# A change to a kernel

A Trainium2 kernel in raw Bass. Each change is traced through the code before it is run; then its result is given, and at the end why.

## The inputs

The reference program's inputs, by name, type and shape:

~~~text
x: float32 [4, 1024, 256]
ctx_1024: float32 [4, 64, 256]
mask_BxS2_bf0: bool [4, 64]
L0_attn_scaling: float32 [64]
L0_attn_qkv_w: float32 [1536, 256]
L0_attn_qkv_b: float32 [1536]
L0_attn_o_w: float32 [256, 1024]
L0_attn_o_b: float32 [256]
L0_xattn_Wq: float32 [256, 256]
L0_xattn_bq: float32 [256]
L0_xattn_Wkv: float32 [256, 512]
L0_xattn_bkv: float32 [512]
L0_xattn_Wout: float32 [256, 256]
L0_xattn_bout: float32 [256]
L0_ffn_signatures_raw: float32 [64, 256]
L0_ffn_knot_values: float32 [8]
L0_ffn_temperature: float32 [1]
L0_ffn_compress_w1: float32 [256, 64]
L0_ffn_compress_b1: float32 [64]
L0_ffn_compress_w2: float32 [64, 2]
L0_ffn_compress_b2: float32 [2]
L0_ffn_spline_w1: float32 [64, 2, 16]
L0_ffn_spline_b1: float32 [64, 16]
L0_ffn_spline_w2: float32 [64, 16, 1]
L0_ffn_spline_b2: float32 [64, 1]
L0_ffn_directions: float32 [64, 256]
L0_ffn_norm_gamma: float32 [256]
L0_ffn_norm_beta: float32 [256]
L0_ffn_output_scale: float32 [1]
~~~

## The kernel

This version passes the check below. Parts that the changes do not touch are left out, as marked.

~~~python
from contextlib import ExitStack
import concourse.bass as bass
from concourse import mybir
F32 = mybir.dt.float32
F32R = mybir.dt.float32r
U8 = mybir.dt.uint8
ALU = mybir.AluOpType
ACT = mybir.ActivationFunctionType
AX = mybir.AxisListType
P = 128
B, S, D = 4, 1024, 256
H, HD, KV = 16, 64, 4
CH = 512
NT = CH // P
CHUNKS = B * S // CH
PER_BATCH = S // CH
KC = D // P
KT = S // P
PAIRS = H // 2
UNITS = CHUNKS * PAIRS
SC = 64
XH = 16
XHD = D // XH
HB = P // XHD
CL, TPC = 8, 8
TILES = CL * TPC
GRID, COMP, KNOTS = 16, 64, 8
SMALL = 4 * GRID + 2
EPS = 1e-5
R_SOFTPLUS_0 = 1.442695041
EARLY, LATE = "early", "late"
PE, ACTE, DVE, POOL, SP = "tensor", "scalar", "vector", "gpsimd", "sync"
COLUMNS = [("q_bias", PAIRS), ("k_bias", KV // 2), ("bq2", KC), ("bk2", KC), ("scaling", 1), ("cb1", 1)]
ROWS = [("v_bias", KV * HD), ("o_bias", D), ("bout2", D), ("gamma", D), ("beta", D), ("cb2", 2), ("knots", KNOTS),
        ("temperature", 1), ("out_scale", 1)]
ROWS_N = sum(n for _, n in ROWS)
INPUTS = [
# ... lines 38 to 58 left out
class Queues:
    def __init__(self, nc, ctx):
        self.nc, self.ctx = nc, ctx
        self.semaphores, self.count = {}, {}
        self.queue = {e: [] for e in (PE, ACTE, DVE, POOL, SP)}
        self.waited = {e: {} for e in self.queue}
    def put(self, engine, stage, instruction, *tokens, dma=False):
        waits = []
        for token in tokens:
            if token is None:
                continue
            name, value = token
            if self.waited[engine].get(name, 0) < value:
                self.waited[engine][name] = value
                waits.append((name, value))
        token = None
        if stage is not None:
            if stage not in self.count:
                self.semaphores[stage] = self.ctx.enter_context(self.nc.semaphore(stage))
                self.count[stage] = 0
            self.count[stage] += 16 if dma else 1
            token = (stage, self.count[stage])
        self.queue[engine].append((waits, instruction, stage, 16 if dma else 1))
        return token
    def play(self, engine, eng):
        for waits, instruction, stage, by in self.queue[engine]:
            for name, value in waits:
                eng.wait_ge(self.semaphores[name], value)
            done = instruction(eng)
            if stage is not None:
                done.then_inc(self.semaphores[stage], by)
class Ring:
    def __init__(self, buffers):
        self.buffers, self.at = buffers, -1
        self.readers = [[] for _ in buffers]
    def take(self):
        self.at = (self.at + 1) % len(self.buffers)
        readers, self.readers[self.at] = self.readers[self.at], None
        assert readers is not None, "a buffer is taken before its readers are known"
        return self.at, self.buffers[self.at], readers
    def free(self, at, *tokens):
        self.readers[at] = list(tokens)
def build(nc, ins, out):
    with ExitStack() as ctx:
        q = Queues(nc, ctx)
        put = q.put
        pool_done = [None]
        def pool(stage, instruction, *tokens):
            pool_done[0] = put(POOL, stage, instruction, *tokens, pool_done[0])
            return pool_done[0]
        def sb(name, shape, dtype=F32):
            return ctx.enter_context(nc.sbuf_tensor(name, shape, dtype))
        def bank(name, banks=1):
            return ctx.enter_context(nc.psum_tensor(name, [P, banks * 512], F32))
# ... lines 113 to 122 left out
        def views(name, parts):
            tile, at, found = sb(name, [P, sum(n for _, n in parts)]), 0, []
            for _, n in parts:
                found.append(tile[:, at:at + n])
                at += n
            return tile, found
        columns, (q_bias, k_bias, bq2, bk2, scaling_column, cb1) = views("columns_sb", COLUMNS)
        rows_sb, (v_bias, o_bias, bout2, gamma, beta, cb2, knots, temperature, out_scale) = views("rows_sb", ROWS)
        minus_half = sb("minus_half", [P, NT])
        wq_hl = sb("wq_hl", [P, 2, KC, H * HD], F32R)
        wk_hl = sb("wk_hl", [P, 2, KC, KV * HD], F32R)
        wv_hl = sb("wv_hl", [P, 2, KC, KV * HD], F32R)
        wo = sb("wo", [P, PAIRS, D])
        x_in = sb("x_in", [P, NT, D])
        xT = Ring([sb(f"xT{i}", [P, 2, KC, CH], F32R) for i in range(3)])
        k_high = sb("k_high", [P, KV, S], F32R)
        k_low = sb("k_low", [P, KV, S], F32R)
        v_all = sb("v_all", [P, KT, KV * HD])
        q_hl = [sb(f"q_hl{i}", [P, 2, CH], F32R) for i in range(3)]
        q_max = [sb(f"q_max{i}", [P, 2, CH], F32R) for i in range(2)]
# ... lines 143 to 149 left out
        wout2 = sb("wout2", [P, KC, D])
        k2T = sb("k2T", [P, KC, B * SC])
        k2_block = sb("k2_block", [P, KC, HB, SC])
        v2_block = sb("v2_block", [P, B, XH // 2, 2, XHD])
        mask_add = sb("mask_add", [P, B * SC])
        route_w = sb("route_w", [P, KC, CL + TILES])
        cw1 = sb("cw1_sb", [P, KC, COMP])
        cw2 = sb("cw2_sb", [COMP, 2])
        table = sb("table", [TILES, SMALL + D])
        knot_step = sb("knot_step", [P, KNOTS - 1])
        inv_temp = sb("inv_temp", [P, 1])
        stats = sb("stats", [P, NT, 6])
        moments = sb("moments", [P, NT, 2])
        rstd = sb("rstd", [P, 2, NT])
        buf_a = sb("buf_a", [P, NT, D])
        buf_b = sb("buf_b", [P, NT, D])
        buf_c = sb("buf_c", [P, KC, CH])
        buf_d = sb("buf_d", [P, KC * CH])
        weights = Ring([sb(f"weights{i}", [P, CH]) for i in range(2)])
        row_stat = sb("row_stat", [P, 3, HB])
        p2T = sb("p2T", [P, 4, CH // 2])
        hT = p2T[0:COMP, 0:2, :].rearrange("p a b -> p (a b)")
        pickT = p2T[0:TILES, 2:4, :].rearrange("p a b -> p (a b)")
        route = sb("route", [P, NT, CL + TILES])
        comp = sb("comp", [P, 3, NT, 2])
        small = sb("small", [P, NT, SMALL])
        words = NT * CL * 8
        part = lambda n, size: buf_c[:, :, :].rearrange("p a b -> p (a b)")[:, n * words:n * words + size]
        gate = part(0, words).rearrange("p (k i c) -> p k i c", k=8, i=NT)
        intervals = part(1, words).rearrange("p (n k) -> p n k", k=KNOTS)
        picked_by = part(2, words).rearrange("p (i c t) -> p i c t", i=NT, c=CL)
        hidden = part(3, 2 * NT * GRID).rearrange("p (a i n) -> p a i n", a=2, i=NT)
        mag = sb("mag", [P, NT])
        def exp_set():
            put(ACTE, None, lambda e: e.preload_act_table_set("natural_log_exp_and_others"))
        exp_set()
        loads = {}
        def load(name, dst, src, *tokens):
            loads[name] = put(SP, f"load_{name}", lambda e: e.dma_start(dst, src), *tokens, dma=True)
            return loads[name]
        load("consts", consts[:, :], ins["consts"])
        def load_x(t, *tokens):
            rows = ins["x"][t * CH:(t + 1) * CH, :].rearrange("(i p) d -> p i d", p=P)
            return load("x_in", x_in[:, :, :], rows, *tokens)
        load_x(0)
        staged = heads_out[:, :, :].rearrange("p a b -> p (a b)")[:, 0:KC * (H + 2 * KV) * HD]
        staged = staged.rearrange("p (c n) -> p c n", c=KC)
        load("qkv_w", staged, ins["qkv_wT"].rearrange("(c p) n -> p c n", p=P))
        load("columns", columns[:, :], ins["columns"])
        load("setup_rows", buf_b[:, 2:4, :].rearrange("p a b -> p (a b)")[:, 0:D + HD], ins["setup_rows"].broadcast_to([P, D + HD]))
        bv2 = buf_b[:, 2, :]
        load("rows", rows_sb[:, :], ins["rows"].broadcast_to([P, ROWS_N]))
        ones_set = put(DVE, "setup_v", lambda e: e.memset(ones[:, :], 1.0))
        def fill(view, value):
            return pool("fills", lambda e: e.memset(view, value))
        half_set = fill(minus_half[:, :], -0.5)
        for i in range(2):
            fill(q_max[i][HD:P, :, :].bitcast(F32), 0.0)
            fill(minus_max[i][:, :, :], 0.0)
        fill(k_low[HD:P, :, :].bitcast(F32), 0.0)
        fill(k_low[HD:HD + 1, :, :].bitcast(F32), 1.0)
        filled = fill(v2_block[:, :, :, :, :], 0.0)
        def soft(k):
            return buf_c[:, :, :].rearrange("p a b -> p (a b)")[:, k * (HD + 1):(k + 1) * (HD + 1)]
        def vector(instruction, *tokens):
            return put(DVE, "softplus", instruction, *tokens)
        scaling, minus, least, e_, u_, log_u, u1 = [soft(k) for k in range(7)]
        g = vector(lambda e: e.tensor_copy(scaling[:, 0:HD], buf_b[:, 3, 0:HD]), loads["setup_rows"])
        g2 = vector(lambda e: e.tensor_copy(scaling[:, HD:HD + 1], scaling_column), loads["columns"])
        g = vector(lambda e: e.tensor_scalar(minus, scaling, -1.0, None, ALU.mult), g, g2)
        g = vector(lambda e: e.tensor_tensor(least, minus, scaling, ALU.min), g)
        g = put(ACTE, "softplus_exp", lambda e: e.activation(e_, least, ACT.Exp), g)
        g = vector(lambda e: e.tensor_scalar(u_, e_, 1.0, None, ALU.add), g)
        logged = put(ACTE, "softplus_ln", lambda e: e.activation(log_u, u_, ACT.Ln), g)
        rounded = vector(lambda e: e.tensor_scalar(u1, u_, -1.0, None, ALU.add), g)
        g = vector(lambda e: e.tensor_scalar(minus, u1, 1e-30, None, ALU.max), rounded)
        g = vector(lambda e: e.reciprocal(least, minus), g)
        g = vector(lambda e: e.tensor_tensor(minus, least, e_, ALU.mult), g)
        g = vector(lambda e: e.tensor_tensor(minus, minus, log_u, ALU.mult), g, logged)
        g = vector(lambda e: e.tensor_scalar(least, u1, 0.0, None, ALU.is_equal), g)
        g = vector(lambda e: e.tensor_tensor(least, least, e_, ALU.mult), g)
        g = vector(lambda e: e.tensor_tensor(minus, minus, least, ALU.add), g)
        g = vector(lambda e: e.scalar_tensor_tensor(
            out=least, in0=scaling, scalar=0.0, in1=minus, op0=ALU.max, op1=ALU.add), g)
        q_scale = minus
        scaled = vector(lambda e: e.tensor_scalar(q_scale, least, R_SOFTPLUS_0 / HD ** 0.5, None, ALU.mult), g)
        q_scaled = vector(lambda e: e.tensor_scalar(
            q_bias[:, :], q_bias[:, :], q_scale[:, HD:HD + 1], None, ALU.mult), scaled, loads["columns"])
        for c in range(KC):
            wq_scaled = staged[:, c, 0:H * HD].rearrange("p (h d) -> p h d", d=HD)
            q_weights = vector(lambda e, w=wq_scaled: e.tensor_tensor(
                w, w, q_scale[:, 0:HD].unsqueeze(1).broadcast_to([P, H, HD]), ALU.mult), scaled, loads["qkv_w"])
        split = {}
        for name, dst, at in (("q", wq_hl, 0), ("k", wk_hl, H * HD), ("v", wv_hl, (H + KV) * HD)):
            n = dst.shape[3]
            src = staged[:, :, at:at + n]
            high = put(DVE, "weights_high", lambda e, d=dst, s=src: e.tensor_copy(d[:, 0], s), loads["qkv_w"], q_weights)
            split[name] = put(DVE, "weights_low", lambda e, d=dst, s=src: e.tensor_tensor(
                d[:, 1], s, d[:, 0].bitcast(F32), ALU.subtract), high)
        norm_done = [None]
        def layer_norm(src, dst, *ready):
            tokens = []
            for i in range(NT):
                tokens.append(put(DVE, "bn_stats", lambda e, i=i: e.bn_stats(stats[:, i, :], src[:, i, :]),
                                  *ready, norm_done[0]))
            for i in range(NT):
                last = put(DVE, "bn_aggr", lambda e, i=i: e.bn_aggr(moments[:, i, :], stats[:, i, :]),
                           tokens[i], norm_done[0])
            add = pool("var_eps", lambda e: e.tensor_scalar(
                rstd[:, 0, :], moments[:, :, 1], EPS, None, ALU.add), last)
            root = pool("rstd", lambda e: e.tensor_tensor(
                rstd[:, 1, :], rstd[:, 0, :], minus_half[:, :], ALU.pow), add, half_set)
            yield LATE
            for i in range(NT):
                norm_done[0] = put(DVE, "normed", lambda e, i=i: e.tensor_scalar(
                    dst[:, i, :], src[:, i, :], moments[:, i, 0:1], rstd[:, 1, i:i + 1],
                    ALU.subtract, ALU.mult), root)
        def transposes(src, c, *ready):
            at, ps, free = misc.take()
            for i in range(NT):
                done = put(PE, "x_transposed" if i == NT - 1 else None, lambda e, i=i: e.transpose(
                    ps[:, i * P:(i + 1) * P], src[:, i, c * P:(c + 1) * P], ident), *ready, *free, loads["consts"])
            return at, ps, done
        x_ready, x_slot = {}, {}
        x_in_loaded = [loads["x_in"]]
        xT_readers = {}
        def prep(t):
            yield LATE
            yield from layer_norm(x_in, x_in, x_in_loaded[0])
            yield EARLY
            slot, buf, free = xT.take()
            x_slot[t] = (slot, buf)
            xT_readers[t] = []
            for c in range(KC):
                at, ps, done = transposes(x_in, c, norm_done[0])
                yield LATE
                high = put(ACTE, "xT_high", lambda e, ps=ps, c=c: e.activation(buf[:, 0, c, :], ps[:, :], ACT.Copy), done, *free)
                low = put(DVE, "xT_low", lambda e, ps=ps, c=c: e.tensor_tensor(
                    buf[:, 1, c, :], ps[:, :], buf[:, 0, c, :].bitcast(F32), ALU.subtract), done, high, *free)
                misc.free(at, low)
                if c < KC - 1:
                    yield EARLY
            x_ready[t] = low
            if t + 1 < CHUNKS:
                x_in_loaded[0] = load_x(t + 1, done)
        def three_products(ps_out, lhs, rhs, stage, *ready):
            terms = [(a, b, c) for c in range(KC) for a, b in ((0, 0), (0, 1), (1, 0))]
            for n, (a, b, c) in enumerate(terms):
                token = put(PE, stage if n == len(terms) - 1 else None, lambda e, a=a, b=b, c=c, n=n: e.matmul(
                    ps_out, lhs(a, c), rhs(b, c), start=n == 0, stop=n == len(terms) - 1), *ready)
            return token
        k_ready, v_ready = {}, {}
        k_read, v_read = {}, {}
        def project_k(b, half, c):
            t = b * PER_BATCH + c
            _, buf = x_slot[t]
            at, ps, free = misc.take()
            done = three_products(ps[:, :], lambda a, kc: wk_hl[:, a, kc, half * P:(half + 1) * P],
                                  lambda a, kc: buf[:, a, kc, :], "k_projected", *free, x_ready[t], split["k"])
            xT_readers[t].append(done)
            yield LATE
            cols = slice(c * CH, (c + 1) * CH)
            for head in range(2):
                g = 2 * half + head
                rows = slice(head * HD, (head + 1) * HD)
                for copy in range(2):
                    high = put(ACTE, "k_high", lambda e, g=g, r=rows, o=copy * HD: e.activation(
                        k_high[o:o + HD, g, cols], ps[r, :], ACT.Identity, bias=k_bias[r, half:half + 1]),
                        done, k_read.get(g), loads["columns"])
                low = put(DVE, "k_low", lambda e, g=g, r=rows: e.scalar_tensor_tensor(
                    out=k_low[0:HD, g, cols], in0=ps[r, :], scalar=k_bias[r, half:half + 1],
                    in1=k_high[r, g, cols].bitcast(F32), op0=ALU.add, op1=ALU.subtract), high)
                k_ready[b, g, c] = low
            misc.free(at, low)
        def project_v(b, half, c):
            t = b * PER_BATCH + c
            _, buf = x_slot[t]
            at, ps, free = misc.take()
            n = KV // 2 * HD
            for i in range(NT):
                done = three_products(
                    ps[:, i * n:(i + 1) * n], lambda a, kc, i=i: buf[:, a, kc, i * P:(i + 1) * P],
                    lambda a, kc: wv_hl[:, a, kc, half * n:(half + 1) * n], "v_projected", *free,
                    x_ready[t], split["v"])
            xT_readers[t].append(done)
            yield LATE
            token = put(DVE, "v_all", lambda e: e.tensor_tensor(
                v_all[:, c * NT:(c + 1) * NT, half * n:(half + 1) * n],
                ps[:, :].rearrange("p (i n) -> p i n", i=NT),
                v_bias[:, half * n:(half + 1) * n].unsqueeze(1).broadcast_to([P, NT, n]), ALU.add),
                done, loads["rows"], v_read.get(half))
            misc.free(at, token)
            v_ready[b, half, c] = token
        q_hl_ready, q_max_ready = {}, {}
        pass2_done, max_taken, shift_done = {}, {}, {}
# ... lines 345 to 350 left out
        def project_q(u):
            t, p = divmod(u, PAIRS)
            slot, buf = x_slot[t]
            dst = q_hl[u % 3]
            at, ps, free = misc.take()
            done = three_products(ps[:, :], lambda a, kc: wq_hl[:, a, kc, p * P:(p + 1) * P],
                                  lambda a, kc: buf[:, a, kc, :], "q_projected", *free, x_ready[t], split["q"])
            xT_readers[t].append(done)
            if p == PAIRS - 1:
# ... lines 360 to 362 left out
            for head in range(2):
                rows, other = slice(head * HD, (head + 1) * HD), slice((1 - head) * HD, (2 - head) * HD)
                high = put(ACTE, "q_high", lambda e, r=rows, h=head: e.activation(
                    dst[r, h, :], ps[r, :], ACT.Identity, bias=q_bias[r, p:p + 1]), done, q_scaled, old)
                low = put(DVE, "q_low", lambda e, r=rows, o=other, h=head: e.scalar_tensor_tensor(
                    out=dst[o, h, :], in0=ps[r, :], scalar=q_bias[r, p:p + 1], in1=dst[r, h, :].bitcast(F32),
# ... lines 369 to 476 left out
        def tail(t):
# ... lines 478 to 658 left out
            cal = [None]
            def calibrate(src, dst, *ready):
                flat = lambda k: gate[:, k].rearrange("p a b -> p (a b)")
                g = put(DVE, "gate", lambda e: e.tensor_scalar(
# ... lines 663 to 686 left out
            def picked(_):
                return picked_by[:, :, :, :].rearrange("p a b c -> p (a b) c")[:, :, 0:KNOTS - 1]
# ... lines 689 to 699 left out
            comp_ready = put(DVE, "tanh", lambda e: e.tensor_scalar(comp[:, 0], comp[:, 2], -2.0, 1.0, ALU.mult, ALU.add), z)
            def first_max(src, dst, ready):
                top = mag[:, :]
                g = put(DVE, "pick", lambda e: e.tensor_reduce(top, src, AX.X, ALU.max), ready)
                g = put(DVE, "pick", lambda e: e.tensor_tensor(
                    src, src, top.unsqueeze(2).broadcast_to([P, NT, CL]), ALU.is_equal), g)
                g = put(DVE, "pick", lambda e: e.tensor_tensor(
                    src, src, rank_row.unsqueeze(1).broadcast_to([P, NT, CL]), ALU.mult), g)
                g = put(DVE, "pick", lambda e: e.tensor_reduce(top, src, AX.X, ALU.max), g)
                return put(DVE, "pick", lambda e: e.tensor_tensor(
                    dst, src, top.unsqueeze(2).broadcast_to([P, NT, CL]), ALU.is_equal), g)
            yield from clusters
            cluster = first_max(gate[:, 3], gate[:, 4], cal[0])
            tiles = route[:, :, CL:].rearrange("p i (c t) -> p i c t", c=CL)
            g = put(DVE, "pick", lambda e: e.tensor_tensor(
                picked_by[:, :, :, :], tiles, gate[:, 4].unsqueeze(3).broadcast_to([P, NT, CL, TPC]), ALU.mult), cluster)
            g = put(DVE, "pick", lambda e: e.tensor_reduce(
                gate[:, 5], picked_by[:, :, :, :].rearrange("p i c t -> p i t c"), AX.X, ALU.add), g)
            yield LATE
            yield from calibrate(gate[:, 5], gate[:, 6], g)
            local = first_max(gate[:, 6], gate[:, 7], cal[0])
            g = put(DVE, "pick", lambda e: e.tensor_tensor(
                picked_by[:, :, :, :], gate[:, 4].unsqueeze(3).broadcast_to([P, NT, CL, TPC]),
                gate[:, 7].unsqueeze(2).broadcast_to([P, NT, CL, TPC]), ALU.mult), local)
            tail_free["route"] = g
            yield EARLY
            at, ps, free = misc.take()
            for i in range(NT):
                done = put(PE, "pickT" if i == NT - 1 else None, lambda e, i=i, ps=ps: e.transpose(
                    ps[0:TILES, i * P:(i + 1) * P], picked_by[:, i, :, :].rearrange("p c t -> p (c t)"), ident), *free, g)
            picks_read = done
            yield LATE
            pk = put(ACTE, "pickT_done", lambda e, ps=ps: e.activation(pickT, ps[0:TILES, :], ACT.Copy), done, tail_free["p2T"])
            misc.free(at, pk)
            yield EARLY
            directions = buf_d[:, :].rearrange("p (i d) -> p i d", i=NT)
            for i in range(NT):
# ... lines 737 to 742 left out
                yield LATE
                a1 = put(ACTE, "small", lambda e, i=i, ps=ps: e.activation(small[:, i, :], ps[:, 0:SMALL], ACT.Copy),
                         done, tail_free.get("small"))
                a2 = put(ACTE, "directions", lambda e, i=i, ps=ps: e.activation(
                    directions[:, i, :], ps[:, SMALL:SMALL + D], ACT.Copy), done, d_free)
                misc.free(at, a1, a2)
                yield EARLY if i < NT - 1 else LATE
            h0, h1 = hidden[:, 0], hidden[:, 1]
            by = lambda k: comp[:, 0, :, k:k + 1].broadcast_to([P, NT, GRID])
            g = put(DVE, "spline", lambda e: e.tensor_tensor(h0, small[:, :, 0:GRID], by(0), ALU.mult), a1, comp_ready)
            g2 = put(DVE, "spline", lambda e: e.tensor_tensor(h1, small[:, :, GRID:2 * GRID], by(1), ALU.mult), a1)
            g = put(DVE, "spline", lambda e: e.tensor_tensor(h0, h0, h1, ALU.add), g2)
            g = put(DVE, "spline", lambda e: e.tensor_tensor(h0, h0, small[:, :, 2 * GRID:3 * GRID], ALU.add), g)
            g = put(DVE, "spline", lambda e: e.scalar_tensor_tensor(
                out=h1, in0=h0, scalar=0.0, in1=small[:, :, 3 * GRID:4 * GRID], op0=ALU.max, op1=ALU.mult), g)
            g = put(DVE, "spline", lambda e: e.tensor_reduce(mag[:, :], h1, AX.X, ALU.add), g)
            g = put(DVE, "spline", lambda e: e.tensor_tensor(mag[:, :], mag[:, :], small[:, :, 4 * GRID], ALU.add), g)
            g = put(DVE, "spline", lambda e: e.tensor_scalar(mag[:, :], mag[:, :], out_scale[:, 0:1], None, ALU.mult),
                    g, loads["rows"])
            tail_free["small"] = tail_free["comp"] = g
            tail_free["c"] = [g, picks_read]
            for i in range(NT):
                y = put(DVE, "y", lambda e, i=i: e.scalar_tensor_tensor(
                    out=buf_b[:, i, :], in0=directions[:, i, :], scalar=mag[:, i:i + 1], in1=buf_b[:, i, :],
                    op0=ALU.mult, op1=ALU.add), g, a2)
            tail_free["d"] = y
            yield LATE
            yield from layer_norm(buf_b, buf_b, y)
            z = pool("gamma", lambda e: e.tensor_tensor(
                buf_b[:, :, :], buf_b[:, :, :], gamma[:, :].unsqueeze(1).broadcast_to([P, NT, D]), ALU.mult),
                norm_done[0], loads["rows"])
            z = pool("beta", lambda e: e.tensor_tensor(
                buf_b[:, :, :], buf_b[:, :, :], beta[:, :].unsqueeze(1).broadcast_to([P, NT, D]), ALU.add), z, loads["rows"])
            z = pool("x3", lambda e: e.tensor_tensor(buf_b[:, :, :], buf_b[:, :, :], buf_a[:, :, :], ALU.add), z)
            tail_free["a"] = z
            stored[t] = put(SP, "store", lambda e: e.dma_start(
                out[rows, :].rearrange("(i p) d -> p i d", p=P), buf_b[:, :, :]), z, dma=True)
        def run(generator):
            for _ in generator:
                pass
        run(prep(0))
        load("wo", wo[:, :, :], ins["o_wT"].rearrange("(j p) n -> p j n", p=P))
        run(prep(1))
        for half in range(2):
            for c in range(PER_BATCH):
                run(project_k(0, half, c))
                run(project_v(0, half, c))
        def setup_tail():
            nonlocal k2_ready, v2_ready, mask_ready, bq2_ready, route_w_ready, temp_ready
            load("wq2", wq2[:, :, :], ins["Wq"].rearrange("(c p) n -> p c n", p=P))
            load("wout2", wout2[:, :, :], ins["Wout"].rearrange("(c p) n -> p c n", p=P))
            wkv = buf_a[:, :, :].rearrange("p a b -> p (a b)").rearrange("p (c n) -> p c n", c=KC)
            load("wkv", wkv, ins["Wkv"].rearrange("(c p) n -> p c n", p=P))
            ctxT = buf_b[:, 0:2, :]
            load("ctxT", ctxT, ins["ctxT"].rearrange("(c p) n -> p c n", p=P))
            mask_words = buf_b[:, 3, HD:2 * HD].bitcast(mybir.dt.uint32)
            mask_u8 = buf_b[:, 3, HD:2 * HD].bitcast(U8)
            load("mask", mask_words, ins["mask"].broadcast_to([P, B * SC // 4]))
            load("sig", buf_c[:, :, 0:TILES], ins["sigT"].rearrange("(c p) n -> p c n", p=P))
            load("cw1", cw1[:, :, :], ins["cw1"].rearrange("(c p) n -> p c n", p=P))
            load("cw2", cw2[:, :], ins["cw2"])
            pad = fill(table[:, :], 0.0)
            parts = (("sw1", 0, 2 * GRID), ("sb1", 2 * GRID, GRID), ("sw2", 3 * GRID, GRID), ("sb2", 4 * GRID, 1),
                     ("directions", SMALL, D))
            for name, at, n in parts:
                table_ready.append(load(name, table[:, at:at + n], ins[name], pad))
            yield LATE
            yield LATE
            bq2_ready = put(DVE, "setup_v", lambda e: e.tensor_scalar(
                bq2[:, :], bq2[:, :], XHD ** -0.5, None, ALU.mult), loads["columns"])
            m = put(DVE, "setup_v", lambda e: e.tensor_copy(mask_add[:, :], mask_u8), loads["mask"])
            mask_ready = put(DVE, "setup_v", lambda e: e.tensor_scalar(
                mask_add[:, :], mask_add[:, :], -3e38, 3.0, ALU.mult, ALU.mult), m)
            yield EARLY
            for m_ in range(KC):
                at, ps, free = misc.take()
                for c in range(KC):
                    done = put(PE, "k2" if c else None, lambda e, m=m_, c=c, ps=ps: e.matmul(
                        ps[:, 0:B * SC], wkv[:, c, m * P:(m + 1) * P], ctxT[:, c, :], start=c == 0, stop=c == 1),
                        *free, loads["wkv"], loads["ctxT"])
                yield LATE
                k2_ready = put(ACTE, "k2T", lambda e, m=m_, ps=ps: e.activation(
                    k2T[:, m, :], ps[:, 0:B * SC], ACT.Identity, bias=bk2[:, m:m + 1]), done, loads["columns"])
                misc.free(at, k2_ready)
                yield EARLY
            for b in range(B):
                at, ps, free = misc.take()
                for hh in range(2):
                    for c in range(KC):
                        done = put(PE, "v2" if c else None, lambda e, b=b, c=c, hh=hh, ps=ps: e.matmul(
                            ps[hh * SC:(hh + 1) * SC, 0:D], ctxT[:, c, b * SC:(b + 1) * SC],
                            wkv[:, c, D:2 * D], start=c == 0, stop=c == 1), *free)
                tail_free["a"] = done
                yield LATE
                for hh in range(2):
                    r = slice(hh * SC, (hh + 1) * SC)
                    v2_ready = put(DVE, "v2_block", lambda e, b=b, hh=hh, r=r, ps=ps: e.tensor_tensor(
                        v2_block[r, b, :, hh, :], ps[r, 0:D].rearrange("p (j a n) -> p j a n", a=2, n=XHD)[:, :, hh, :],
                        bv2[r, :].rearrange("p (j a n) -> p j a n", a=2, n=XHD)[:, :, hh, :], ALU.add),
                        done, loads["setup_rows"], filled)
                misc.free(at, v2_ready)
                yield EARLY if b < B - 1 else LATE
            raw = buf_c[:, :, 0:TILES]
            tern, diff = buf_c[:, :, TILES:2 * TILES], buf_c[:, :, 2 * TILES:3 * TILES]
            g = put(DVE, "sigs", lambda e: e.tensor_scalar(diff, raw, -0.3, None, ALU.is_lt), loads["sig"])
            g2 = put(DVE, "sigs", lambda e: e.tensor_scalar(tern, raw, 0.3, None, ALU.is_gt), loads["sig"])
            g = put(DVE, "sigs", lambda e: e.tensor_tensor(tern, tern, diff, ALU.subtract), g2)
            g = put(DVE, "sigs", lambda e: e.tensor_tensor(diff, tern, raw, ALU.subtract), g)
            sig = route_w[:, :, CL:]
            g = put(DVE, "sigs", lambda e: e.tensor_tensor(sig, raw, diff, ALU.add), g)
            by_tile = sig.rearrange("p k (c t) -> p k t c", c=CL)
            total, negative = buf_c[:, :, 192:192 + CL], buf_c[:, :, 208:208 + CL]
            g = put(DVE, "sigs", lambda e: e.tensor_tensor(total, by_tile[:, :, 0, :], by_tile[:, :, 1, :], ALU.add), g)
            for i in range(2, TPC):
                g = put(DVE, "sigs", lambda e, i=i: e.tensor_tensor(total, total, by_tile[:, :, i, :], ALU.add), g)
            yield LATE
            g = put(DVE, "sigs", lambda e: e.tensor_scalar(negative, total, 0.0, None, ALU.is_lt), g)
            g = put(DVE, "sigs", lambda e: e.tensor_scalar(total, total, 0.0, None, ALU.is_gt), g)
            route_w_ready = put(DVE, "sigs", lambda e: e.tensor_tensor(
                route_w[:, :, 0:CL], total, negative, ALU.subtract), g)
            tail_free["c"] = [route_w_ready]
            g = put(DVE, "setup_v", lambda e: e.tensor_scalar(inv_temp[:, :], temperature, 1e-6, None, ALU.add), loads["rows"])
            g = put(DVE, "setup_v", lambda e: e.reciprocal(mag[:, 0:1], inv_temp[:, :]), g)
            g = put(DVE, "setup_v", lambda e: e.tensor_scalar(inv_temp[:, :], mag[:, 0:1], -1.0, None, ALU.mult), g)
            temp_ready = put(DVE, "setup_v", lambda e: e.tensor_tensor(
                knot_step[:, :], knots[:, 1:KNOTS], knots[:, 0:KNOTS - 1], ALU.subtract), g, loads["rows"])
        k2_ready = v2_ready = mask_ready = bq2_ready = route_w_ready = temp_ready = None
        table_ready = []
        Q_AHEAD, MAX_AHEAD, SHIFT_AHEAD, PV_BEHIND, FINISH_BEHIND = 14, 11, 4, 2, 4
        background = [setup_tail()]
        extra = {}
        def at_step(step, piece):
            extra.setdefault(step, []).append(piece)
        period = PAIRS * KT
        for b in range(B):
            start = b * PER_BATCH * period
            if b + 1 < B:
                at_step(start + 2 * KT, ("prep", 2 * b + 2))
                at_step(start + 6 * KT, ("prep", 2 * b + 3))
                last = start + (PER_BATCH - 1) * period
                for half in range(2):
                    for c in range(PER_BATCH):
                        at_step(last + (4 * half + 4) * KT + 1 + 2 * c, ("k", b + 1, half, c))
                        at_step(last + (4 * half + 5) * KT + 2 + 2 * c, ("v", b + 1, half, c))
        for t in range(CHUNKS):
            at_step((t + 1) * period + FINISH_BEHIND + 1, ("tail", t))
        units, preps = [], []
        wanted = {}
        def go_on(generators, at, phase):
            if at >= len(generators) or wanted.get(generators[at], EARLY) != phase:
                return False
            wanted[generators[at]] = next(generators[at], None)
            return True
        for step in range(-Q_AHEAD, UNITS * KT + FINISH_BEHIND + 2):
            def unit_at(offset):
                u, r = divmod(step + offset, KT)
                return (u, r) if 0 <= u < UNITS else (None, r)
            u, r = unit_at(Q_AHEAD)
            if u is not None and r == 0:
                units.append(project_q(u))
            u, r = unit_at(SHIFT_AHEAD)
            if u is not None and r == 0:
                units.append(shift_rows(u))
            u, r = unit_at(-(KT - 1) - FINISH_BEHIND)
            if u is not None and r == 0:
                units.append(finish(u))
            for what, *rest in extra.get(step, []):
                if what == "tail":
                    background.append(tail(*rest))
                else:
                    preps.append({"k": project_k, "v": project_v, "prep": prep}[what](*rest))
            u, i = unit_at(MAX_AHEAD)
            if u is not None:
                take_max(u, i)
            for at in range(len(units)):
# ... lines 918 to 920 left out
            u, kt = unit_at(-PV_BEHIND)
            if u is not None:
                attend(u, kt)
            for at in range(len(units)):
# ... lines 925 to 927 left out
            u, kt = unit_at(0)
            if u is not None:
                score_keys(u, kt)
            for generators in (units, preps, background):
                generators[:] = [g for g in generators if wanted.get(g, EARLY) is not None]
        for generators in (preps, background):
            for generator in generators:
                run(generator)
        last_store = stored[CHUNKS - 1]
        block = ctx.enter_context(nc.Block())
        @block.tensor
        def _(eng):
            q.play(PE, eng)
        @block.scalar
        def _(eng):
            q.play(ACTE, eng)
        @block.vector
        def _(eng):
            q.play(DVE, eng)
        @block.gpsimd
        def _(eng):
            q.play(POOL, eng)
        @block.sync
        def _(eng):
            q.play(SP, eng)
            eng.wait_ge(q.semaphores[last_store[0]], last_store[1])
def kernel(**inputs):
# ... lines 955 to 964 left out
    arrays = {
# ... lines 966 to 968 left out
        "columns": np.concatenate([
            qkv_b[0:H * HD].reshape(PAIRS, P).T, qkv_b[H * HD:(H + KV) * HD].reshape(KV // 2, P).T,
            a["L0_xattn_bq"].reshape(KC, P).T, a["L0_xattn_bkv"][0:D].reshape(KC, P).T,
            np.tile(a["L0_attn_scaling"], 2).reshape(P, 1), np.tile(a["L0_ffn_compress_b1"], 2).reshape(P, 1)], axis=1),
# ... lines 973 to 993 left out
    in_map, ins = {}, {}
    for name, shape in INPUTS:
# ... lines 996 to 998 left out
        ins[name] = nc.dram_tensor(f"in_{name}", shape, mybir.dt.from_np(array.dtype), kind="ExternalInput").ap()
    out = nc.dram_tensor("out_x", (B * S, D), F32, kind="ExternalOutput").ap()
# ... lines 1001 to 1004 left out
~~~

## The check

Each version is built for the chip and then run in the instruction-level simulator with its race detector on. The run must end, and the outputs must be finite and agree with the reference within bounds. A version can fail by a data race, a semaphore race, a deadlock, NaN or inf, wrong values, a read of memory that it has not written, or a refusal by the build. The simulator fills memory that was never written with NaN and refuses most reads of bytes that still belong to an earlier tile. The race detector takes semaphore waits and drains, with what follows from them, as order. Queue order serves between TensorE's matmuls and transposes, except in the row-tile case below; on another engine it does not order a compute instruction's write after an earlier compute instruction's read, whatever the distance. It also counts as data races, when nothing orders them, two engines on one PSUM bank and 32-partition quadrant, reads included; two matmuls from different row tiles of one tiling mode into one bank and quadrant; and two Pool instructions in which different Q7 cores both read or both write the same 16 partitions, the cores being counted from each operand's start partition. A wait on an engine's compute instruction covers its earlier compute instructions. Most reads of SBUF or PSUM bytes last written under another tensor's name are refused, padding included.

## Change 1, to the kernel above

~~~diff
--- before.py
+++ after.py
@@ -188,10 +188,10 @@
             loads[name] = put(SP, f"load_{name}", lambda e: e.dma_start(dst, src), *tokens, dma=True)
             return loads[name]
         load("consts", consts[:, :], ins["consts"])
-        def load_x(t, *tokens):
+        def load_x(t, dst, *tokens):
             rows = ins["x"][t * CH:(t + 1) * CH, :].rearrange("(i p) d -> p i d", p=P)
-            return load("x_in", x_in[:, :, :], rows, *tokens)
-        load_x(0)
+            return load("x_first" if dst is buf_a else "x_in", dst[:, :, :], rows, *tokens)
+        x_loaded = {0: (x_in, load_x(0, x_in)), 1: (buf_a, load_x(1, buf_a))}
         staged = heads_out[:, :, :].rearrange("p a b -> p (a b)")[:, 0:KC * (H + 2 * KV) * HD]
         staged = staged.rearrange("p (c n) -> p c n", c=KC)
         load("qkv_w", staged, ins["qkv_wT"].rearrange("(c p) n -> p c n", p=P))
@@ -209,43 +209,45 @@
         fill(k_low[HD:P, :, :].bitcast(F32), 0.0)
         fill(k_low[HD:HD + 1, :, :].bitcast(F32), 1.0)
         filled = fill(v2_block[:, :, :, :, :], 0.0)
-        def soft(k):
-            return buf_c[:, :, :].rearrange("p a b -> p (a b)")[:, k * (HD + 1):(k + 1) * (HD + 1)]
-        def vector(instruction, *tokens):
-            return put(DVE, "softplus", instruction, *tokens)
-        scaling, minus, least, e_, u_, log_u, u1 = [soft(k) for k in range(7)]
-        g = vector(lambda e: e.tensor_copy(scaling[:, 0:HD], buf_b[:, 3, 0:HD]), loads["setup_rows"])
-        g2 = vector(lambda e: e.tensor_copy(scaling[:, HD:HD + 1], scaling_column), loads["columns"])
-        g = vector(lambda e: e.tensor_scalar(minus, scaling, -1.0, None, ALU.mult), g, g2)
-        g = vector(lambda e: e.tensor_tensor(least, minus, scaling, ALU.min), g)
-        g = put(ACTE, "softplus_exp", lambda e: e.activation(e_, least, ACT.Exp), g)
-        g = vector(lambda e: e.tensor_scalar(u_, e_, 1.0, None, ALU.add), g)
-        logged = put(ACTE, "softplus_ln", lambda e: e.activation(log_u, u_, ACT.Ln), g)
-        rounded = vector(lambda e: e.tensor_scalar(u1, u_, -1.0, None, ALU.add), g)
-        g = vector(lambda e: e.tensor_scalar(minus, u1, 1e-30, None, ALU.max), rounded)
-        g = vector(lambda e: e.reciprocal(least, minus), g)
-        g = vector(lambda e: e.tensor_tensor(minus, least, e_, ALU.mult), g)
-        g = vector(lambda e: e.tensor_tensor(minus, minus, log_u, ALU.mult), g, logged)
-        g = vector(lambda e: e.tensor_scalar(least, u1, 0.0, None, ALU.is_equal), g)
-        g = vector(lambda e: e.tensor_tensor(least, least, e_, ALU.mult), g)
-        g = vector(lambda e: e.tensor_tensor(minus, minus, least, ALU.add), g)
-        g = vector(lambda e: e.scalar_tensor_tensor(
-            out=least, in0=scaling, scalar=0.0, in1=minus, op0=ALU.max, op1=ALU.add), g)
-        q_scale = minus
-        scaled = vector(lambda e: e.tensor_scalar(q_scale, least, R_SOFTPLUS_0 / HD ** 0.5, None, ALU.mult), g)
-        q_scaled = vector(lambda e: e.tensor_scalar(
-            q_bias[:, :], q_bias[:, :], q_scale[:, HD:HD + 1], None, ALU.mult), scaled, loads["columns"])
-        for c in range(KC):
-            wq_scaled = staged[:, c, 0:H * HD].rearrange("p (h d) -> p h d", d=HD)
-            q_weights = vector(lambda e, w=wq_scaled: e.tensor_tensor(
-                w, w, q_scale[:, 0:HD].unsqueeze(1).broadcast_to([P, H, HD]), ALU.mult), scaled, loads["qkv_w"])
-        split = {}
-        for name, dst, at in (("q", wq_hl, 0), ("k", wk_hl, H * HD), ("v", wv_hl, (H + KV) * HD)):
-            n = dst.shape[3]
-            src = staged[:, :, at:at + n]
-            high = put(DVE, "weights_high", lambda e, d=dst, s=src: e.tensor_copy(d[:, 0], s), loads["qkv_w"], q_weights)
-            split[name] = put(DVE, "weights_low", lambda e, d=dst, s=src: e.tensor_tensor(
-                d[:, 1], s, d[:, 0].bitcast(F32), ALU.subtract), high)
+        q_scaled, split = None, {}
+        def softplus_and_weights():
+            nonlocal q_scaled
+            def soft(k):
+                return buf_c[:, :, :].rearrange("p a b -> p (a b)")[:, k * (HD + 1):(k + 1) * (HD + 1)]
+            def vector(instruction, *tokens):
+                return put(DVE, "softplus", instruction, *tokens)
+            scaling, minus, least, e_, u_, log_u, u1 = [soft(k) for k in range(7)]
+            g = vector(lambda e: e.tensor_copy(scaling[:, 0:HD], buf_b[:, 3, 0:HD]), loads["setup_rows"])
+            g2 = vector(lambda e: e.tensor_copy(scaling[:, HD:HD + 1], scaling_column), loads["columns"])
+            g = vector(lambda e: e.tensor_scalar(minus, scaling, -1.0, None, ALU.mult), g, g2)
+            g = vector(lambda e: e.tensor_tensor(least, minus, scaling, ALU.min), g)
+            g = put(ACTE, "softplus_exp", lambda e: e.activation(e_, least, ACT.Exp), g)
+            g = vector(lambda e: e.tensor_scalar(u_, e_, 1.0, None, ALU.add), g)
+            logged = put(ACTE, "softplus_ln", lambda e: e.activation(log_u, u_, ACT.Ln), g)
+            rounded = vector(lambda e: e.tensor_scalar(u1, u_, -1.0, None, ALU.add), g)
+            g = vector(lambda e: e.tensor_scalar(minus, u1, 1e-30, None, ALU.max), rounded)
+            g = vector(lambda e: e.reciprocal(least, minus), g)
+            g = vector(lambda e: e.tensor_tensor(minus, least, e_, ALU.mult), g)
+            g = vector(lambda e: e.tensor_tensor(minus, minus, log_u, ALU.mult), g, logged)
+            g = vector(lambda e: e.tensor_scalar(least, u1, 0.0, None, ALU.is_equal), g)
+            g = vector(lambda e: e.tensor_tensor(least, least, e_, ALU.mult), g)
+            g = vector(lambda e: e.tensor_tensor(minus, minus, least, ALU.add), g)
+            g = vector(lambda e: e.scalar_tensor_tensor(
+                out=least, in0=scaling, scalar=0.0, in1=minus, op0=ALU.max, op1=ALU.add), g)
+            q_scale = minus
+            scaled = vector(lambda e: e.tensor_scalar(q_scale, least, R_SOFTPLUS_0 / HD ** 0.5, None, ALU.mult), g)
+            q_scaled = vector(lambda e: e.tensor_scalar(
+                q_bias[:, :], q_bias[:, :], q_scale[:, HD:HD + 1], None, ALU.mult), scaled, loads["columns"])
+            for c in range(KC):
+                wq_scaled = staged[:, c, 0:H * HD].rearrange("p (h d) -> p h d", d=HD)
+                q_weights = vector(lambda e, w=wq_scaled: e.tensor_tensor(
+                    w, w, q_scale[:, 0:HD].unsqueeze(1).broadcast_to([P, H, HD]), ALU.mult), scaled, loads["qkv_w"])
+            for name, dst, at in (("q", wq_hl, 0), ("k", wk_hl, H * HD), ("v", wv_hl, (H + KV) * HD)):
+                n = dst.shape[3]
+                src = staged[:, :, at:at + n]
+                high = put(DVE, "weights_high", lambda e, d=dst, s=src: e.tensor_copy(d[:, 0], s), loads["qkv_w"], q_weights)
+                split[name] = put(DVE, "weights_low", lambda e, d=dst, s=src: e.tensor_tensor(
+                    d[:, 1], s, d[:, 0].bitcast(F32), ALU.subtract), high)
         norm_done = [None]
         def layer_norm(src, dst, *ready):
             tokens = []
@@ -271,11 +273,12 @@
                     ps[:, i * P:(i + 1) * P], src[:, i, c * P:(c + 1) * P], ident), *ready, *free, loads["consts"])
             return at, ps, done
         x_ready, x_slot = {}, {}
-        x_in_loaded = [loads["x_in"]]
+        x_read = {}
         xT_readers = {}
         def prep(t):
-            yield LATE
-            yield from layer_norm(x_in, x_in, x_in_loaded[0])
+            x_in, loaded = x_loaded[t]
+            yield LATE
+            yield from layer_norm(x_in, x_in, loaded)
             yield EARLY
             slot, buf, free = xT.take()
             x_slot[t] = (slot, buf)
@@ -290,8 +293,10 @@
                 if c < KC - 1:
                     yield EARLY
             x_ready[t] = low
-            if t + 1 < CHUNKS:
-                x_in_loaded[0] = load_x(t + 1, done)
+            x_read[t] = done
+            follower = t + 1 if t else 2
+            if t != 1 and follower < CHUNKS:
+                x_loaded[follower] = x_in, load_x(follower, x_in, done)
         def three_products(ps_out, lhs, rhs, stage, *ready):
             terms = [(a, b, c) for c in range(KC) for a, b in ((0, 0), (0, 1), (1, 0))]
             for n, (a, b, c) in enumerate(terms):
@@ -780,25 +785,24 @@
         def run(generator):
             for _ in generator:
                 pass
+        load("wo", wo[:, :, :], ins["o_wT"].rearrange("(j p) n -> p j n", p=P))
         run(prep(0))
-        load("wo", wo[:, :, :], ins["o_wT"].rearrange("(j p) n -> p j n", p=P))
         run(prep(1))
-        for half in range(2):
-            for c in range(PER_BATCH):
-                run(project_k(0, half, c))
-                run(project_v(0, half, c))
+        softplus_and_weights()
+        for c in range(PER_BATCH):
+            run(project_k(0, 0, c))
         def setup_tail():
             nonlocal k2_ready, v2_ready, mask_ready, bq2_ready, route_w_ready, temp_ready
             load("wq2", wq2[:, :, :], ins["Wq"].rearrange("(c p) n -> p c n", p=P))
             load("wout2", wout2[:, :, :], ins["Wout"].rearrange("(c p) n -> p c n", p=P))
             wkv = buf_a[:, :, :].rearrange("p a b -> p (a b)").rearrange("p (c n) -> p c n", c=KC)
-            load("wkv", wkv, ins["Wkv"].rearrange("(c p) n -> p c n", p=P))
+            load("wkv", wkv, ins["Wkv"].rearrange("(c p) n -> p c n", p=P), x_read[1])
             ctxT = buf_b[:, 0:2, :]
             load("ctxT", ctxT, ins["ctxT"].rearrange("(c p) n -> p c n", p=P))
             mask_words = buf_b[:, 3, HD:2 * HD].bitcast(mybir.dt.uint32)
             mask_u8 = buf_b[:, 3, HD:2 * HD].bitcast(U8)
-            load("mask", mask_words, ins["mask"].broadcast_to([P, B * SC // 4]))
-            load("sig", buf_c[:, :, 0:TILES], ins["sigT"].rearrange("(c p) n -> p c n", p=P))
+            load("mask", mask_words, ins["mask"].broadcast_to([P, B * SC // 4]), q_scaled)
+            load("sig", buf_c[:, :, 0:TILES], ins["sigT"].rearrange("(c p) n -> p c n", p=P), q_scaled)
             load("cw1", cw1[:, :, :], ins["cw1"].rearrange("(c p) n -> p c n", p=P))
             load("cw2", cw2[:, :], ins["cw2"])
             pad = fill(table[:, :], 0.0)
@@ -874,6 +878,9 @@
         def at_step(step, piece):
             extra.setdefault(step, []).append(piece)
         period = PAIRS * KT
+        for what, half in (("v", 0), ("k", 1), ("v", 1)):
+            for c in range(PER_BATCH):
+                at_step(-Q_AHEAD, (what, 0, half, c))
         for b in range(B):
             start = b * PER_BATCH * period
             if b + 1 < B:
~~~

### Trace

1. Hunks in order.
 - Loads: `load_x(t, dst, ...)` writes chunk 0 into `x_in` (semaphore `load_x_in`) and chunk 1 into `buf_a` (new semaphore `load_x_first`). `x_loaded` maps chunk to (buffer, token).
 - Softplus and weight splitting become `softplus_and_weights()`, with `nonlocal q_scaled`. They write `buf_c`, `q_bias`, `staged`, `wq_hl`, `wk_hl` and `wv_hl`.
 - `prep` takes its source from `x_loaded[t]`, records `x_read[t]` and chooses the next load.
 - `wo` is loaded earlier. Softplus follows both preps. Only K of half 0 is projected up front.
 - `wkv` waits `x_read[1]`; `mask` and `sig` wait `q_scaled`.
 - The other six projections are registered at step -14.

2. Python binding. `q_scaled, split = None, {}` stands in `build`, so `nonlocal` is legal. `project_q` reads `q_scaled` when it is called, at step -14 or later, after `softplus_and_weights()` has run. `x_in, loaded = x_loaded[t]` makes `x_in` local to `prep` before its first use, and each generator keeps its own cell for the lambdas. `load` binds `dst` and `src` per call. `dst is buf_a` compares the tensor object itself, so the name picks the right semaphore.

3. Chunk sequence. t=0: `x_in`, token 16; at the end `follower = 2`, so `x_loaded[2] = (x_in, load_x_in 32)`. t=1: `buf_a`, token `load_x_first` 16; `t != 1` is false, so no load. t=2: `follower = 3`, value 48. t=6: follower 7. t=7: 8 is not below `CHUNKS`. Every entry exists before its `prep`. Can the second DMA's increments satisfy the wait for 16? It waits for `done`, the last transpose of prep 0. That follows `norm_done[0]`, which follows `bn_stats` after its wait on 16. The increments therefore come after that wait.

4. Overwriting `x_in` with chunk 2 while chunk 1 is not yet prepared: chunk 1 lives in `buf_a`, so nothing is lost. The reads of chunk 0 are `bn_stats`, `normed` and eight transposes. `done` is the last transpose, and its wait covers the earlier ones and, through `norm_done[0]`, the Vector work.

5. `buf_a` in its new role. The first write is the `x_first` DMA at the head of the SP queue; then come the norm in place and transposes of `buf_a`. The next writer is `load("wkv", wkv, ..., x_read[1])`. Without a token this would race, because the SP queue's wait for chunk 2 refers only to prep 0. The token is prep 1's last transpose on PE, which covers the norm writes too. After that `tail_free["a"] = done` guards as before. Reads of `wkv` wait `loads["wkv"]`, and the bytes keep the name `buf_a`.

6. Softplus after the preps: `sig` writes `buf_c[:, :, 0:64]`, flat 0..63 and 512..575. Soft slots are 65 words: `scaling` 0..64, `minus` 65..129, `least` 130..194, `e_` 195..259, up to 454. So `sig` overwrites `scaling`. Its last reader is the `scalar_tensor_tensor`; `scaled` waits for that and `q_scaled` waits for `scaled`. The load waits `q_scaled`, so it is ordered. Before the change the chunk 1 load's wait ahead of it on SP did this; the new token replaces it.

7. Does `q_scaled` suffice for what follows it? `q_weights` reads `minus` (65..128) after `q_scaled`. The `sigs` instructions write `tern` at flat 64..127 and `diff` at 128..191, and queue order on Vector does not order a write after a read. But `weights_high` has `q_weights` among its tokens, so Vector has itself waited for the last softplus instruction before any `sigs` instruction. `total` at 192..199 and `negative` at 208..215 lie over `least` and `e_`. Scalar wrote `e_`, and the Vector reader waited for that; the `softplus_exp` read of `least` is covered by the same token. All ordered.

8. `mask` writes `buf_b[:, 3, 64:128]`. `setup_rows` fills `buf_b[:, 2, :]` and `buf_b[:, 3, 0:64]`, so the two are disjoint. `ctxT` uses rows 0 and 1, also disjoint. Its unguarded load meets no reader, as the preps never touch `buf_b`.

9. `staged` aliases `heads_out`. Do the later splits finish before attention writes there? `project_v` waits `split["v"]`, the last split. `finish` and `attend` are left out; `v_ready` is the token offered to `attend`, and reaching unit 0's output needs V. The split was already last in the old code, so nothing here moves it past V.

10. Zero fills. `k_low[HD:P]`, `q_max` and `minus_max` are filled on Pool. The norms wait `root`, later in the `pool_done` chain, and PE's transposes wait `norm_done`. That route is intact, since the preps still precede every score.

11. Order among queues: can they cycle? Every token is produced by an earlier `put`, and each queue plays in `put` order. Scalar: `xT_high` of preps 0 and 1, then `softplus_exp`. Vector: the norms and `xT_low`, then softplus. SP: all first loads, `wo`, chunk 2 (waits PE), then `wkv`. Chunk 1 no longer depends on prep 0. No cycle arises.

12. Deferred projections. `preps` at step -14 holds v0c0, v0c1, k1c0, k1c1, v1c0, v1c1. The driving lines 918-920 and 925-927 are left out; if the head of `preps` gets one EARLY and one LATE per step, they end at steps -14 to -9. Needs: unit 0 is attended from step 2 with V half 0. K half 1 is needed by units from p=4, whose maxima start at 32-11=21, and V half 1 by step 34. Later batches obtain theirs the same staggered way: K half 1 of batch 1 is registered at 64+64+1=129, after batch 1's scores have begun. So per-key `k_ready[b, g, c]` and `v_ready[b, half, c]` are built for this.

13. `misc` holders, under that same driving. Step -14: `project_q(0)` and v0c0; `setup_tail` takes none yet. Step -13: v0c1. Steps -12 to -9: one projection and at most one `setup_tail` piece, each freed in LATE. That makes at most two at once. Existing steps already have such company: at step 106 both a V projection and a `project_q` start ((106+14)/8 = 15), with a tail in progress. The ring's size is left out, but demand does not visibly rise.

14. `xT` life: slots 0 and 1 hold t=0 and t=1. The deferred readers append to `xT_readers` by step -9. Slot 0 is next wanted by prep 3, registered at step 48, after `project_q(7)` at step 42. Destinations `k_high[.., 2..3]` and V half 1 columns have no earlier reader in batch 0, so empty `k_read.get(g)` and `v_read.get(half)` are right.

15. Weighing. No printed line leaves an access unordered or unwritten. The riskiest new access is `wkv` over chunk 1 in `buf_a`, closed by `x_read[1]`; second is `sig` over `scaling`, closed by `q_scaled` with the `q_weights` wait behind it. What remains uncertain is the left-out scheduling and ring size. The forecast is that the version passes.

Verdict before the run: it passes the check (chance of passing: 87 in 100).

### Result

The version passed the check.

## Why change 1 passed

A near version failed with a semaphore race:

~~~text
SemaphoreRace: DVE (I-14359) waits for semaphore $101 load_x_in >= 16, which can be met by SP (I-22364) (incremented it to 16) and also by SP (I-22365) (incremented it to 32): on hardware the wait may pass after either.
~~~

From that version to this one:

~~~diff
--- before.py
+++ after.py
@@ -191,5 +191,5 @@
         def load_x(t, dst, *tokens):
             rows = ins["x"][t * CH:(t + 1) * CH, :].rearrange("(i p) d -> p i d", p=P)
-            return load("x_in", dst[:, :, :], rows, *tokens)
+            return load("x_first" if dst is buf_a else "x_in", dst[:, :, :], rows, *tokens)
         x_loaded = {0: (x_in, load_x(0, x_in)), 1: (buf_a, load_x(1, buf_a))}
         staged = heads_out[:, :, :].rearrange("p a b -> p (a b)")[:, 0:KC * (H + 2 * KV) * HD]
@@ -802,6 +802,6 @@
             mask_words = buf_b[:, 3, HD:2 * HD].bitcast(mybir.dt.uint32)
             mask_u8 = buf_b[:, 3, HD:2 * HD].bitcast(U8)
-            load("mask", mask_words, ins["mask"].broadcast_to([P, B * SC // 4]))
-            load("sig", buf_c[:, :, 0:TILES], ins["sigT"].rearrange("(c p) n -> p c n", p=P))
+            load("mask", mask_words, ins["mask"].broadcast_to([P, B * SC // 4]), q_scaled)
+            load("sig", buf_c[:, :, 0:TILES], ins["sigT"].rearrange("(c p) n -> p c n", p=P), q_scaled)
             load("cw1", cw1[:, :, :], ins["cw1"].rearrange("(c p) n -> p c n", p=P))
             load("cw2", cw2[:, :], ins["cw2"])
~~~

The change puts the loads of chunks 0 and 1 on the SP queue back to back, with no wait between them: `x_loaded = {0: (x_in, load_x(0, x_in)), 1: (buf_a, load_x(1, buf_a))}`. The separate destinations keep the bytes apart. The semaphores are kept apart by `"x_first" if dst is buf_a else "x_in"`.

The near version named both loads `x_in`. Its message shows the effect: DVE waits for `load_x_in >= 16`, which the SP instruction that raises it to 16 or the one that raises it to 32 can meet. These are likely the loads of chunks 0 and 1, and the waiter likely the first `bn_stats`. The Trainium skill's DMA page gives the rule: DMAs that share a queue need not complete in order, and two in flight on one semaphore can fill each other's count, so each in-flight slot needs its own.

With the new name, `load_x_first` has a single load. On `load_x_in`, chunk 2's load waits for `done`, the last transpose of `prep(0)`. That follows `norm_done[0]`, and so the DVE wait for 16. In the passing kernel the same wait was safe because chunk 1 was loaded only by `load_x(t + 1, done)` at the end of `prep(0)`.

On a chip. No chip run of this version is shown, and a pass in the simulator leaves that open.

The trace in hindsight. The forecast was right. Step 3 decided it: the next `load_x_in` increment comes only after the wait on 16. Step 2 says "the name picks the right semaphore" but does not spell out that chunks 0 and 1 are in flight together, and step 15 ranks `wkv` and `sig` as riskiest instead.

Step 9's "The split was already last in the old code" holds for the order of the three splits, but it leaves out that all three stood before both `prep` calls and now follow them. Its conclusion stands, as `project_v` waits `split["v"]`.

Steps 9, 12 and 13 leaned on left-out lines for attention, stepping and the `misc` ring; the pass settles those doubts for the simulator.

To carry over. When a change prefetches a second DMA before the first one's wait has passed, check that the two loads count on different semaphores, even if their destinations differ; on a shared one, where the wait is for the first load's count alone, the later DMA must be ordered after that wait or after the increments that the wait counts.
